# A change to a kernel

A Trainium2 kernel in raw Bass. Each change is traced through the code before it is run; then its result is given, and at the end why.

## The inputs

From the reference program:

~~~python
kernel_name = 'mk_vit_tower_d1_tok_img768_r4_37714f'
~~~

The reference program's inputs, by name, type and shape:

~~~text
x: float32 [64, 3, 112, 112]
L0_tok_ln1_g: float32 [3840]
L0_tok_ln1_b: float32 [3840]
L0_tok_w1: float32 [3840, 192]
L0_tok_b1: float32 [192]
L0_tok_ln2_g: float32 [960]
L0_tok_ln2_b: float32 [960]
L0_tok_w2: float32 [960, 192]
L0_tok_b2: float32 [192]
L0_attn_ln_g: float32 [192]
L0_attn_ln_b: float32 [192]
L0_attn_qw: float32 [192, 192]
L0_attn_qb: float32 [192]
L0_attn_kw: float32 [192, 192]
L0_attn_kb: float32 [192]
L0_attn_vw: float32 [192, 192]
L0_attn_vb: float32 [192]
L0_attn_inw: float32 [576, 192]
L0_attn_inb: float32 [576]
L0_attn_mow: float32 [192, 192]
L0_attn_mob: float32 [192]
L0_attn_ow: float32 [192, 192]
L0_attn_ob: float32 [192]
L0_ffn_norm1_w: float32 [192]
L0_ffn_norm1_b: float32 [192]
L0_ffn_qkv_w: float32 [576, 192]
L0_ffn_qkv_b: float32 [576]
L0_ffn_proj_w: float32 [192, 192]
L0_ffn_proj_b: float32 [192]
L0_ffn_norm2_w: float32 [192]
L0_ffn_norm2_b: float32 [192]
L0_ffn_w_gate: float32 [192, 8]
L0_ffn_W1: float32 [8, 192, 768]
L0_ffn_b1: float32 [8, 768]
L0_ffn_W2: float32 [8, 768, 192]
L0_ffn_b2: float32 [8, 192]
~~~

## The kernel

This version passes the check below. Parts that the changes do not touch are left out, as marked.

~~~python
from contextlib import ExitStack
import concourse.bass as bass
from concourse import mybir
F32 = mybir.dt.float32
BF16 = mybir.dt.bfloat16
I32 = mybir.dt.int32
U32 = mybir.dt.uint32
ALU = mybir.AluOpType
ACT = mybir.ActivationFunctionType
X = mybir.AxisListType.X
P = 128
B = 64
G = 7
T = G * G
D = 192
H2 = D // 2
EPS = 1e-5
CELL = 16
NC = 8
CH = 3
KC = CELL * CELL * CH // P
PATCH = 5 * CELL * CELL * CH
WAVE = PATCH // 4
NA = 7 * B
NB = 6 * B
WH = 6
WHD = D // WH
NWT = 11
ORDER = (0, 1, 2, 3, 4, 8, 9, 10, 5, 6, 7)
GELUS = ((48, 66), (0, 22), (22, 42), (42, 48))
POS = 66
FRONT = 0
STAT = 34
AH = 12
AHD = D // AH
NP = B // 2
E = 8
HID = 768
HC = HID // P
LOW = D - P
W1C = HID + HID // 2
ROWS = 128
NT = (2 * B * T + E * (ROWS - 1)) // ROWS
R = B * T + ROWS
DX = D + 1
NROW = E * R + ROWS
FAR = 1 << 20
TT = (T + 1) // 2
PIECES = [(q, lo, hi) for lo, hi in ((0, T - 1), (T - 1, T)) for q in range(2)]
UNIT_AT = [(1, 2, 16), (2, 1, 16), (3, 0, 32)]
C_ID = 0
C_MK = C_ID + P
C_INV = C_MK + 10
C_SIX = C_INV + 4
C_KM = C_SIX + 2
C_NH = C_KM + 6
C_EPS = C_NH + 2
C_EI = C_EPS + 2
C_VAL = C_EI + E
C_ER = C_VAL + 2
C_J = C_ER + E
C_L8 = C_J + NT
C_TRI = C_L8 + E * E
C_ROW = C_TRI + P
C_SW = C_ROW + 2 * NP
C_SC = C_SW + 6 * STAT
NCONST = C_SC + 2
def run_slots(eng, n, depth, slot, unroll=2, start=0, stop=None):
    def at(t, k, u, full):
        def item(lag):
            if not full and not 0 <= t - lag < n:
                return None
            return (t - lag, (u - lag) % unroll, k + (u - lag) // unroll)
        return item
    first = -(-(depth - 1) // unroll)
    last = n // unroll
    for t in range(start, first * unroll if stop is None else stop):
        slot(at(t, t // unroll, t % unroll, False))
    if stop is not None:
        return
    with eng.Fori(first, last) as k:
        for u in range(unroll):
            slot(at(unroll * k + u, k, u, True))
    for t in range(last * unroll, n + depth - 1):
        slot(at(t, t // unroll, t % unroll, False))
class Windows:
    def __init__(self, nc, ctx, sb, sem, A, const, ones, xnT, wqkv, colg, mowT, owT, hall, base_d, pe1, pt1, pp, s):
        self.A = A
        self.mowR = sb("mowR", [P, H2])
        self.nc, self.const, self.ones, self.xnT, self.wqkv, self.colg, self.mowT, self.owT = nc, const, ones, xnT, wqkv, colg, mowT, owT
        self.hall, self.base_d, self.pe1, self.pt1, self.pp, self.s = hall, base_d, pe1, pt1, pp, s
        own = ExitStack()
        self.prod = sb("prod", [P, 3, 3, D], to=own)
# ... lines 94 to 118 left out
        def add_up(item):
            if not item(0):
                return
            i = item(0)[0]
            if not isinstance(i, int) or i < NWT - 1:
                pool.wait_ge(self.w_prod, i + 2)
            if not isinstance(i, int) or i > 0:
                pool.wait_ge(self.o_T, i)
            pool.wait_ge(self.w_pv, i + 1)
            nc.gpsimd.tensor_tensor(self.ob[:], self.pv[:, :, 0], self.pv[:, :, 1], ALU.add)
            pool.drain()
            nc.gpsimd.tensor_tensor(self.ob[:], self.ob[:], self.pv[:, :, 2], ALU.add).then_inc(self.w_o, 1)
# ... lines 131 to 134 left out
        pe1, pt1, pp, stg = self.pe1, self.pt1, self.pp, self.stg
# ... lines 136 to 183 left out
    def stage(self, act, i, u):
        if isinstance(i, int) and i < 2:
            act.wait_ge(self.s["tok_mm"], 25)
        else:
            act.wait_ge(self.stg_used, i - 1)
        for h in range(2):
            src = self.xnT[:, h, FRONT + 6 * ORDER[i]:FRONT + 6 * ORDER[i] + 6, :].rearrange("p (w s) b -> p s w b", s=3)
            last = self.nc.scalar.activation(self.stg[0:H2, u, h].rearrange("p s (w b) -> p s w b", w=2), src, ACT.Copy)
        last.then_inc(self.stg_set, 1)
    def scalar(self, act, begin):
        nc = self.nc
        pe1, pt1, pp, gall, colg = self.pe1, self.pt1, self.pp, self.gall, self.colg
        def gelu(n):
            act.drain()
            part = gall[:, :, GELUS[n][0]:GELUS[n][1]].rearrange("p h t b -> p h (t b)")
            nc.scalar.activation(part, part, ACT.Gelu).then_inc(self.gelu_set, 1)
        def qkv(i, u, s):
            if s == 0 and not (isinstance(i, int) and i < 2):
                act.wait_ge(self.qkv_free, i - 1)
            act.wait_ge(self.qkv_mm, 3 * i + s + 1)
            b = 2 * ((u + s) % 2)
            y = pp if isinstance(i, int) and i == 0 and s == 1 else pe1[:, b:b + 2]
            nc.scalar.activation(self.qkv[:, u, s].rearrange("p (n f) -> p n f", n=2), y[:, :, 0:288], ACT.Copy).then_inc(self.qkv_out, 1)
# ... lines 207 to 241 left out
    def set_ones_row(self, dve):
        self.nc.vector.memset(self.stg[H2:H2 + 1, :, 1].rearrange("p u s n -> p u (s n)"), 1.0).then_inc(self.ones_row, 1)
    def pool_tokens(self, dve, src, dst, n):
        v, xnT = self.nc.vector, self.xnT
        out = xnT[:, :, dst:dst + n, :]
        x = [xnT[:, :, src + q:src + q + 3 * n - 2:3, :] for q in range(3)]
        v.tensor_tensor(out, x[0], x[1], ALU.add)
        dve.drain()
        v.tensor_tensor(out, out, x[2], ALU.add)
        dve.drain()
        v.tensor_scalar(out, out, 1 / 3, None, ALU.mult)
    def vector(self, dve, begin):
# ... lines 254 to 299 left out
        for u in range(15):
            a, b = starts[u], starts[u + 1]
            dve.wait_ge(self.gelu_set, next(n + 1 for n in (1, 2, 3) if b - 2 < GELUS[n][1]))
            for lo, hi, src in (((0, 1, 0), (1, b, 0)) if u == 0 else ((a, b, a - 1),)):
                n = hi - lo
                last = v.tensor_tensor(acc[:, :, lo:hi], gall[:, :, src:src + n], g12[:, :, u:u + 1].to_broadcast([H2, 2, n, B]), ALU.add)
        last.then_inc(self.acc_set, 1)
    def sync(self, sp, bs_st, heads):
        for n in range(4):
            sp.wait_ge(bs_st[n], 112)
        for dst, src in ((self.mowT[:], self.A["mowT"]), (self.mowR[:], self.A["mowR"]), (self.owT[0:H2], self.A["owT"]), (self.owT[H2:H2 + 1, 1, :], self.A["ob"])):
            sp.dma_start(dst, src).then_inc(self.s["ow_ld"], 16)
        rows = self.base_d.rearrange("t (i q) d -> q t i d", q=2)
        for q in range(2):
            sp.dma_start(self.hall[q * B:q * B + T], rows[q, 0:T]).then_inc(self.s["base_ld"], 16)
            sp.dma_start(self.hall[q * B + T:(q + 1) * B], rows[q, 0:B - T]).then_inc(self.s["base_ld"], 16)
        sp.wait_ge(self.s["fold_out"], 2)
        sp.dma_start(self.accT[H2:H2 + 1, 1], self.ones[0:NP]).then_inc(self.acc_row, 16)
        sp.wait_ge(self.so_out, NWT)
        heads.load_weights(sp)
class Heads:
    def __init__(self, nc, ctx, sb, sem, A, const, ones, colg, x2, kbd, hall, wins, xs_d, yy_d, out, pe1, pt1, pp, s):
        self.nc, self.A, self.const, self.ones, self.colg, self.x2, self.kbd, self.hall = nc, A, const, ones, colg, x2, kbd, hall
        self.wins, self.xs_d, self.yy_d, self.out = wins, xs_d, yy_d, out
        self.pe1, self.pt1, self.pp, self.s = pe1, pt1, pp, s
        own = ExitStack()
        self.w1 = sb("ew1", [P, 2, W1C], to=own)
        self.b1 = sb("eb1", [P, 2, HC], to=own)
        self.xs = sb("xs", [P, 2, DX], to=own)
        self.xsT = sb("xsT", [P, 2, ROWS], to=own)
        self.hT = sb("hT", [P, 2, HC, ROWS], to=own)
        self.ys = sb("ys", [P, 2, D], to=own)
        own.close()
        self.st = sb("st", [P, 32])
        self.bn = sb("bn", [P, 2, 6])
        self.xh2 = sb("xh2", [P, D])
# ... lines 336 to 343 left out
        self.xn = sb("xn", [P, 2, D])
        self.xsrc = sb("xsrc", [P, 2, 2, DX])
        self.xnT2 = sb("xnT2", [P, 2, P])
        self.lg = sb("lg", [P, E])
# ... lines 348 to 355 left out
        self.dst = sb("dst", [P, 2, 2], I32)
        self.zero = sb("zero", [P, DX])
        self.mf = sb("mf", [P, 6, NT * E])
        self.nf = sb("nf", [P, 4, E])
        self.wqk = sb("wqk", [P, 2, 3 * D])
        self.wproj = sb("wproj", [P, 2, D])
        self.wgate = sb("wgate", [P, 2, E])
        self.n2 = sb("n2", [P, 2, 2])
        self.gates = sb("gates", [P, NP, 2])
        self.egs = sb("egs", [P, NP])
        self.rn = sb("rn", [P, NP, 2])
        self.meta = sb("meta", [1, 3, NT], I32)
        self.w1s = sb("w1s", [P, E, W1C])
        self.w2s = sb("w2s", [P, E, HC * D])
        self.b1s = sb("b1s", [P, E, HC])
        self.b2s = sb("b2s", [P, E, D])
        self.xdum = sb("xdum", [P, 2])
        self.yixs = sb("yixs", [P, NT], I32)
        self.yix = sb("yix", [P, 2], I32)
        self.yl = x2[:].rearrange("p (a i k) d -> p a i k d", a=4, i=4)
        self.a_var, self.a_r, self.a_x, self.a_xh, self.a_T, self.a_xT = sem("a_var"), sem("a_r"), sem("a_x"), sem("a_xh"), sem("a_T"), sem("a_xT")
        self.a_kk, self.a_qkv, self.a_q, self.a_v, self.a_k, self.b_s, self.b_sub = sem("a_kk"), sem("a_qkv"), sem("a_q"), sem("a_v"), sem("a_k"), sem("b_s"), sem("b_sub")
        self.b_ex, self.b_pT, self.b_pTo, self.b_pv, self.b_on = sem("b_ex"), sem("b_pT"), sem("b_pTo"), sem("b_pv"), sem("b_on")
        self.c_T, self.c_out, self.c_proj, self.c_var, self.c_r = sem("c_T"), sem("c_out"), sem("c_proj"), sem("c_var"), sem("c_r")
        self.c_x, self.c_nT, self.d_out, self.d_lg, self.d_oh = sem("c_x"), sem("c_nT"), sem("d_out"), sem("d_lg"), sem("d_oh")
        self.d_rank, self.d_eg, self.d_dst, self.d_src = sem("d_rank"), sem("d_eg"), sem("d_dst"), sem("d_src")
        self.pad_set, self.mix_mm, self.mix_out, self.hw_ld, self.init, self.tot, self.meta_set = sem("pad_set"), sem("mix_mm"), sem("mix_out"), sem("hw_ld"), sem("init"), sem("tot"), sem("meta_set")
        self.zero_st, self.e_T, self.e_xT, self.e_h, self.e_g = sem("zero_st"), sem("e_T"), sem("e_xT"), sem("e_h"), sem("e_g")
        self.e_y, self.e_out, self.y_free, self.dum_set = sem("e_y"), sem("e_out"), sem("y_free"), sem("dum_set")
        self.o_st, self.res_set, self.d_lgo, self.xs_used, self.o_set = sem("o_st"), sem("res_set"), sem("d_lgo"), sem("xs_used"), sem("o_set")
        self.scat = [sem("scat0"), sem("scat1")]
        self.e_w = [sem("e_w0"), sem("e_w1")]
        self.ew_ld, self.e_wc, self.y2_set = sem("ew_ld"), sem("e_wc"), sem("y2_set")
        self.e_st = [sem("e_st0"), sem("e_st1")]
        self.y_ld = [sem(f"y_ld{n}") for n in range(4)]
    def store(self, eng, n, q):
        eng.wait_ge(self.o_set, n + 1)
        for half, lo, hi in PIECES:
            if half == q:
                dst = self.out.rearrange("(i q) t d -> q t i d", q=2)[q, lo:hi, 4 * n:4 * n + 4]
                eng.dma_start(dst, self.hall[q * B + lo:q * B + hi, 4 * n:4 * n + 4]).then_inc(self.o_st, 16)
    def area(self, g):
        bank = self.pt1[:, 1] if g % 2 == 0 else self.pe1[:, 3]
        return bank[:, 0:2 * D].rearrange("p (i d) -> p i d", i=2)
    def mix(self, pe, pieces):
        mm, accT, owT = self.nc.tensor.matmul, self.wins.accT, self.wins.owT
        for g in pieces:
            if g >= 2:
                pe.wait_ge(self.mix_out, g - 1)
            for n in range(2):
                mm(self.area(g)[:, n], accT[0:H2, 0, 2 * g + n], owT[0:H2, 0], start=True, stop=False)
                last = mm(self.area(g)[:, n], accT[:, 1, 2 * g + n], owT[:, 1], start=False, stop=True)
            last.then_inc(self.mix_mm, 1)
    def mixed(self, dve, pieces):
        for g in pieces:
            dve.wait_ge(self.mix_mm, g + 1)
            rows = self.hall[:, 2 * g:2 * g + 2]
            self.nc.vector.tensor_tensor(rows, rows, self.area(g), ALU.add).then_inc(self.mix_out, 1)
    def zero_tails(self, eng, experts):
        for e in experts:
            at = eng.value_load(self.meta[0:1, 2, e:e + 1], min_val=0, max_val=E * R - ROWS)
            eng.dma_start(self.xs_d[bass.ds(at, ROWS)], self.zero[:]).then_inc(self.zero_st, 16)
    def pads(self, pool):
        for t in (self.wqk, self.wproj, self.wgate):
            pool.drain()
            self.nc.gpsimd.memset(t[H2:P].rearrange("p a f -> p (a f)"), 0.0).then_inc(self.pad_set, 1)
        pool.drain()
    def gpsimd(self, pool):
        nc, st, g = self.nc, self.st, self.nc.gpsimd
        pool.wait_ge(self.wins.qkv_free, NWT)
        self.clear(pool)
        pool.wait_ge(self.wins.so_out, NWT)
        self.pads(pool)
        eps, mhalf = self.const[:, C_EPS:C_EPS + 1], self.const[:, C_NH:C_NH + 1]
        def slot(item):
            a, c, d = item(0), item(4), item(8)
# ... lines 432 to 436 left out
            if a or c:
                lo, n = (0 if a else 1), (2 if a and c else 1)
                r = st[:, 4 + lo:4 + lo + n]
                g.tensor_tensor(r, st[:, 1 + 2 * lo:2 + 2 * lo + 2 * (n - 1):2], self.const[:, C_EPS:C_EPS + n], ALU.add)
                pool.drain()
                g.tensor_tensor(r, r, self.const[:, C_NH:C_NH + n], ALU.pow)
                pool.drain()
            if a:
                g.tensor_tensor(st[:, 6:7], st[:, 1:2], st[:, 4:5], ALU.mult)
                pool.drain()
                g.tensor_tensor(st[:, 6:7], st[:, 6:7], st[:, 4:5], ALU.mult)
                pool.drain()
                g.tensor_tensor(st[:, 6:7], st[:, 6:7], eps, ALU.add)
                pool.drain()
                g.tensor_tensor(st[:, 6:7], st[:, 6:7], mhalf, ALU.pow).then_inc(self.a_r, 1)
            if c:
                g.tensor_copy(st[:, 8:9], st[:, 5:6])
                g.tensor_scalar(st[:, 9:10], st[:, 2:3], st[:, 5:6], -1.0, ALU.mult, ALU.mult)
                pool.drain()
                g.tensor_copy(self.rn[:, bass.ds(c[0], 1), :].rearrange("p o k -> p (o k)"), st[:, 8:10]).then_inc(self.c_r, 1)
            if d:
                i, u, _ = d
                pool.wait_ge(self.d_src, i + 1)
                pool.wait_ge(self.d_dst, i + 1)
                g.tensor_copy(self.xsrc[:, u, :, D:DX], self.const[:, C_ROW:C_ROW + 2 * NP].rearrange("p (i k) -> p i k", k=2)[:, bass.ds(i, 1), :].rearrange("p o k -> p k o"))
                pool.drain()
                for k in range(2):
                    g.indirect_dma_start(self.xs_d[:, :], bass.IndirectOffsetOnAxis(ap=self.dst[:, u, k:k + 1], axis=0),
                                         self.xsrc[:, u, k], None, bounds_check=E * R - 1, oob_is_err=False).then_inc(self.scat[u], 16)
            else:
                pool.drain()
        run_slots(pool, NP, 9, slot)
        for n in range(0, NP, 8):
            g.tensor_tensor(self.hall[:, n:n + 8], self.hall[:, n:n + 8], self.x2[:, n:n + 8], ALU.add).then_inc(self.res_set, 1)
        pool.drain()
        held = self.xdum[:, 0:1], self.xdum[:, 1:2]
        def expert(item):
            if (a := item(4)):
                i, u, h = a
                pool.drain()
                pool.wait_ge(self.e_out, i + 1)
                pool.wait_ge(self.e_st[u], 16 * h)
                g.tensor_tensor(held[0], held[1], held[1], ALU.add)
                g.tensor_copy(self.yix[:, u:u + 1], self.yixs[:, bass.ds(i, 1)])
                pool.drain()
                g.indirect_dma_start(self.yy_d[:, :], bass.IndirectOffsetOnAxis(ap=self.yix[:, u:u + 1], axis=0),
                                     self.ys[:, u], None, bounds_check=2 * NP * P - 1, oob_is_err=False).then_inc(self.e_st[u], 16)
            if (b := item(1)):
                i, u, h = b
                pool.drain()
                pool.wait_ge(self.e_w[u], 16 * h + 16)
                g.tensor_tensor(held[0], held[1], held[1], ALU.add)
                g.tensor_copy(self.yixs[:, bass.ds(i, 1)], self.xs[:, u, D:DX]).then_inc(self.xs_used, 1)
        pool.wait_ge(self.dum_set, 1)
        run_slots(pool, NT, 5, expert)
    def clear(self, pool):
        g = self.nc.gpsimd
        def put(t, value):
            g.memset(t, value)
            pool.drain()
        pool.drain()
        put(self.pm[:], 0.0)
        put(self.vbd[:], 0.0)
        put(self.vbd[0:T, :, :, AHD:AHD + 1], 1.0)
        put(self.vbd[B:B + T, :, :, 2 * AHD + 1:2 * AHD + 2], 1.0)
        put(self.acc[:], 0.0)
        g.tensor_copy(self.acc[0:1], self.const[0:1, C_ER:C_ER + E])
        pool.drain()
        for t in (self.xT2, self.onT, self.qT, self.xnT2):
            put(t[H2:P].rearrange("p a n -> p (a n)"), 0.0)
        put(self.kbd[H2:P].rearrange("p m h g t -> p (m h g t)"), 0.0)
        put(self.zero[:], 0.0)
        put(self.xT2[H2:H2 + 1, 1], 1.0)
        put(self.onT[H2:H2 + 1, 1], 1.0)
        put(self.zero[:, D:DX], float(FAR))
        pool.drain().then_inc(self.init, 2)
    def vector(self, dve):
        nc, v, st, const, hall, x2 = self.nc, self.nc.vector, self.st, self.const, self.hall, self.x2
        pe1, pp = self.pe1, self.pp
        dve.drain().then_inc(self.e_T, 2)
# ... lines 517 to 522 left out
        def row(t, i):
            return t[:, bass.ds(i, 1), :].rearrange("p o d -> p (o d)")
        def slot(item):
            n0, n1, n2, n3, n6, n7 = (item(lag) and item(lag)[0] for lag in (0, 1, 2, 3, 6, 7))
            lg = self.lg
            dve.drain()
# ... lines 529 to 534 left out
            if n0 is not None:
                v.bn_stats(self.bn[:, 0], row(hall, n0))
            dve.drain()
            if n0 is not None:
                v.bn_aggr(st[:, 0:2], self.bn[:, 0]).then_inc(self.a_var, 1)
            if n2 is not None:
                dve.wait_ge(self.b_s, n2 + 1)
# ... lines 542 to 562 left out
            if n0 is not None:
                dve.wait_ge(self.a_r, n0 + 1)
                v.tensor_scalar(row(x2, n0), row(hall, n0), st[:, 0:1], st[:, 4:5], ALU.subtract, ALU.mult).then_inc(self.a_x, 1)
                if isinstance(n0, int) and n0 < 5:
                    self.mixed(dve, [3 * n0 + 1, 3 * n0 + 2] if n0 else [2, 3])
            if n7 is not None:
                u, h = item(7)[1:]
                dve.wait_ge(self.d_rank, n7 + 1)
                t = self.t8
                v.tensor_tensor(t[:, 1:3], self.oh[:], self.pt1[:, 1:2, 0:E].to_broadcast([P, 2, E]), ALU.mult)
                v.tensor_tensor(self.acc[:], self.acc[:], self.ohs[:], ALU.add)
            dve.drain()
            if n7 is not None:
                v.tensor_reduce(self.df[:], t[:, 1:3], X, ALU.add)
            if n6 is not None:
                v.tensor_tensor(self.oh[:], const[:, C_EI:C_EI + E].unsqueeze(1).to_broadcast([P, 2, E]),
                                self.idx[:].unsqueeze(2).to_broadcast([P, 2, E]), ALU.is_equal)
            dve.drain()
            if n7 is not None:
                dve.wait_ge(self.scat[u], 32 * h)
                v.tensor_scalar(self.dst[:, u], self.df[:], const[:, C_VAL + 1:C_VAL + 2], None, ALU.add).then_inc(self.d_dst, 1)
            if n6 is not None:
                v.tensor_tensor(self.ohs[:], self.oh[:, 0], self.oh[:, 1], ALU.add).then_inc(self.d_oh, 1)
            if n3 is not None:
                dve.wait_ge(self.c_r, n3)
                dve.wait_ge(self.c_proj, n3 + 1)
                v.tensor_tensor(row(x2, n3), row(x2, n3), pe1[:, 2, 256:256 + D], ALU.add)
                dve.drain()
                v.bn_stats(self.bn[:, 1], row(x2, n3))
                dve.drain()
                v.bn_aggr(st[:, 2:4], self.bn[:, 1]).then_inc(self.c_var, 1)
            o = pp[:, 1, 256:256 + AH * (AHD + 1)].rearrange("p (h d) -> p h d", h=AH)
            if n2 is not None:
                dve.wait_ge(self.b_pv, n2 + 1)
                v.reciprocal(self.mx2[:], o[:, :, AHD:AHD + 1].rearrange("p h o -> p (h o)"))
                dve.drain()
                dve.wait_ge(self.c_T, n2)
                v.tensor_tensor(self.on[:].rearrange("p (h d) -> p h d", h=AH), o[:, :, 0:AHD],
                                self.mx2[:].unsqueeze(2).to_broadcast([P, AH, AHD]), ALU.mult).then_inc(self.b_on, 1)
            if isinstance(n0, int) and 0 < n0 < 5:
                self.mixed(dve, [3 * n0 + 3])
        run_slots(dve, NP, 8, slot)
        dve.drain().then_inc(self.tot, 1)
        dve.wait_ge(self.tot, 2)
        nf, mf = self.nf, self.mf
        cnt, cnt256, nt, cum = (nf[:, n] for n in range(4))
        ge = mf[:, 0].rearrange("p (j e) -> p j e", e=E)
        js, ers = const[:, C_J:C_J + NT], const[:, C_ER:C_ER + E]
        v.tensor_tensor(cnt, pe1[:, 3, 0:E], ers, ALU.subtract)
        dve.drain()
        v.tensor_scalar(cnt256, cnt, 1 / ROWS, None, ALU.mult)
        dve.drain()
        ng = NT // 2
        gt = mf[:, 1, 0:E * ng].rearrange("p (e m) -> p e m", e=E)
        v.tensor_tensor(gt, cnt256.unsqueeze(2).to_broadcast([P, E, ng]), js[:, 0:ng].unsqueeze(1).to_broadcast([P, E, ng]), ALU.is_gt)
        dve.drain()
        v.tensor_reduce(nt, gt, X, ALU.add)
        dve.drain()
        pr = mf[:, 2, 0:E * E].rearrange("p (e f) -> p e f", e=E)
        v.tensor_tensor(pr, const[:, C_L8:C_L8 + E * E].rearrange("p (e f) -> p e f", e=E), nt.unsqueeze(1).to_broadcast([P, E, E]), ALU.mult)
        dve.drain()
        v.tensor_reduce(cum, pr, X, ALU.add)
        dve.drain()
        v.tensor_tensor(ge, js.unsqueeze(2).to_broadcast([P, NT, E]), cum.unsqueeze(1).to_broadcast([P, NT, E]), ALU.is_ge)
        dve.drain()
        te, tl = mf[:, 3, 0:NT], mf[:, 4, 0:NT]
        v.tensor_reduce(te, ge, X, ALU.add)
        v.tensor_tensor(mf[:, 5].rearrange("p (j e) -> p j e", e=E), ge, nt.unsqueeze(1).to_broadcast([P, NT, E]), ALU.mult)
        dve.drain()
        v.tensor_reduce(tl, mf[:, 5].rearrange("p (j e) -> p j e", e=E), X, ALU.add)
        dve.drain()
        v.tensor_tensor(tl, js, tl, ALU.subtract)
        dve.drain()
        v.tensor_scalar(tl, tl, float(ROWS), None, ALU.mult)
        dve.drain()
        v.scalar_tensor_tensor(tl, te, float(R), tl, ALU.mult, ALU.add)
        dve.drain()
        v.tensor_scalar(self.meta[:, 0], te[0:1], float(E - 1), None, ALU.min)
        v.tensor_scalar(self.meta[:, 1], tl[0:1], float(E * R), None, ALU.min)
        v.tensor_tensor(self.meta[:, 2, 0:E], cnt[0:1], ers[0:1], ALU.add)
        dve.drain().then_inc(self.meta_set, 1)
        dve.wait_ge(self.d_eg, NP)
        g1, g2 = self.gates[:, :, 0], self.gates[:, :, 1]
        v.tensor_scalar(g1, self.egs[:], 1.0, None, ALU.add)
        dve.drain()
        v.reciprocal(g1, g1)
        dve.drain()
        v.tensor_tensor(g2, g1, self.egs[:], ALU.mult)
        for n in range(2):
            dve.wait_ge(self.scat[n], 16 * NP)
        v.memset(self.xdum[:], 0.0).then_inc(self.dum_set, 1)
        dve.wait_ge(self.ew_ld, 16 * 4)
        def expert(item):
            if (a := item(1)):
                i, u, h = a
                e = dve.value_load(self.meta[0:1, 0, bass.ds(i, 1)], min_val=0, max_val=E - 1)
                dve.wait_ge(self.e_g, 2 * i + 2)
                v.tensor_copy(self.b1[:, u], self.b1s[:, bass.ds(e, 1), :].rearrange("p o c -> p (o c)"))
                v.tensor_copy(self.w1[:, u], self.w1s[:, bass.ds(e, 1), :].rearrange("p o f -> p (o f)"))
                dve.drain().then_inc(self.e_wc, 1)
            if (c := item(3)):
                i, u, h = c
                e = dve.value_load(self.meta[0:1, 0, bass.ds(i, 1)], min_val=0, max_val=E - 1)
                dve.wait_ge(self.e_y, i + 1)
                dve.wait_ge(self.e_st[u], 16 * h)
                v.tensor_tensor(self.ys[:, u], pp[:, u, 0:D], self.b2s[:, bass.ds(e, 1), :].rearrange("p o d -> p (o d)"), ALU.add).then_inc(self.e_out, 1)
                dve.drain().then_inc(self.y_free, 1)
        run_slots(dve, NT, 5, expert)
        dve.wait_ge(self.res_set, NP // 8)
        for n in range(NP // 4):
            dve.wait_ge(self.y_ld[n % 4], 32 * (n // 4) + 32)
            for i in range(4):
                m = 4 * n + i
                v.scalar_tensor_tensor(hall[:, m], self.yl[:, n % 4, i, 0], self.gates[:, m, 0:1], hall[:, m], ALU.mult, ALU.add)
            dve.drain()
            dve.wait_ge(self.y2_set, n + 1)
            v.tensor_tensor(hall[:, 4 * n:4 * n + 4], hall[:, 4 * n:4 * n + 4], self.yl[:, n % 4, :, 1], ALU.add).then_inc(self.o_set, 1)
    def scalar(self, act):
        nc, f, pe1, pt1, pp, colg = self.nc, self.nc.scalar.activation, self.pe1, self.pt1, self.pp, self.colg
        act.wait_ge(self.init, 2)
        def row(t, i):
            return t[:, bass.ds(i, 1), :].rearrange("p o d -> p (o d)")
        def col(i, k):
            return self.rn[:, bass.ds(i, 1), k:k + 1].rearrange("p o k -> p (o k)")
        def slot(item):
            n0, n1, n2, n3, n4, n5, n6, n7 = (item(lag) and item(lag)[0] for lag in (0, 1, 2, 3, 4, 5, 6, 7))
            if n2 is not None:
                act.wait_ge(self.b_sub, n2 + 1)
# ... lines 691 to 703 left out
            if n2 is not None:
                for k, (lo, hi) in enumerate(((4, 6), (0, 4))):
                    act.wait_ge(self.b_pT, 2 * n2 + k + 1)
                    f(self.pT[:, lo:hi].rearrange("p h n -> p (h n)"), pe1[:, k, 0:(hi - lo) * P], ACT.Copy).then_inc(self.b_pTo, 1)
            if n0 is not None:
                act.wait_ge(self.a_x, n0 + 1)
                f(self.xh2[:], self.x2[:, bass.ds(n0, 1), :].rearrange("p o d -> p (o d)"), ACT.Copy, scale=self.st[:, 6:7]).then_inc(self.a_xh, 1)
            if n4 is not None:
                act.wait_ge(self.c_r, n4 + 1)
                f(self.xn[:, item(4)[1]], row(self.x2, n4), ACT.Identity, bias=col(n4, 1), scale=col(n4, 0)).then_inc(self.c_x, 1)
            if n0 is not None:
                act.wait_ge(self.a_T, n0 + 1)
# ... lines 716 to 720 left out
                for m in range(2):
                    for e in range(2):
                        src = pp[m * B:m * B + T, 0, 256:256 + D].rearrange("p (h e d) -> p h e d", e=2, d=AHD)[:, :, e]
                        last = f(self.vbd[e * B:e * B + T, m, :, e * (AHD + 1):e * (AHD + 1) + AHD], src, ACT.Copy)
                last.then_inc(self.a_v, 1)
            if n6 is not None:
                u = item(6)[1]
                act.wait_ge(self.d_oh, n6 + 1)
                m8 = self.m8[:, u]
                f(self.egs[:, bass.ds(n6, 1)], m8[:, 0:1], ACT.Exp, bias=m8[:, 1:2], scale=-1.0).then_inc(self.d_eg, 1)
            if n7 is not None:
                u, h = item(7)[1:]
                act.wait_ge(self.scat[u], 32 * h)
                f(self.xsrc[:, u, :, 0:D], self.x2[:, bass.ds(n7, 1), :].to_broadcast([P, 2, D]), ACT.Identity, bias=col(n7, 1), scale=col(n7, 0)).then_inc(self.d_src, 1)
        run_slots(act, NP, 8, slot)
        act.wait_ge(self.meta_set, 1)
        self.zero_tails(act, range(1, E, 2))
        def expert(item):
            if not (b := item(1)):
                return
            i, u, h = b
            act.wait_ge(self.e_T, i + 3)
            for h in range(2):
                last = f(self.xsT[:, h], pt1[:, u, h * ROWS:(h + 1) * ROWS], ACT.Identity, bias=self.n2[:, h, 1:2], scale=self.n2[:, h, 0:1])
            last.then_inc(self.e_xT, 1)
        def hidden(item, part):
            if not (b := item(2)):
                return
            i, u, h = b
            if part == 0:
                act.wait_ge(self.e_wc, i + 1)
                act.wait_ge(self.y_free, i + 1)
                act.wait_ge(self.e_h, i + 1)
            for c in range(3 * part, 3 * part + 3):
                last = f(self.hT[:, u, c], pe1[:, 2 * u + c % 2, (c // 2) * ROWS:(c // 2 + 1) * ROWS], ACT.Gelu, bias=self.b1[:, u, c:c + 1])
            last.then_inc(self.e_g, 1)
        def both(item):
            hidden(item, 0)
            expert(item)
            hidden(item, 1)
        run_slots(act, NT, 5, both)
        for n in range(NP // 4):
            act.wait_ge(self.y_ld[n % 4], 32 * (n // 4) + 32)
# ... lines 764 to 770 left out
    def tensor(self, pe):
        nc, mm, T_, pe1, pt1, pp = self.nc, self.nc.tensor.matmul, self.nc.tensor.transpose, self.pe1, self.pt1, self.pp
        ident, const = self.const[:, C_ID:C_ID + P], self.const
# ... lines 774 to 778 left out
        def slot(item):
            n0, n1, n2, n3, n5, n7 = (item(lag) and item(lag)[0] for lag in (0, 1, 2, 3, 5, 7))
            if n2 is not None:
                pe.wait_ge(self.a_q, n2 + 1)
# ... lines 783 to 787 left out
                last.then_inc(self.b_s, 1)
            if n7 is not None:
                pe.wait_ge(self.d_oh, n7 + 1)
                pe.wait_ge(self.d_dst, n7)
                mm(pt1[:, 1, 0:E], self.ones[:], self.acc[:], start=True, stop=False)
                mm(pt1[:, 1, 0:E], const[:, C_TRI:C_TRI + P], self.ohs[:], start=False, stop=True).then_inc(self.d_rank, 1)
# ... lines 794 to 863 left out
        mm(pe1[:, 3, 0:E], self.ones[:], self.acc[:], start=True, stop=True).then_inc(self.tot, 1)
        pe.wait_ge(self.meta_set, 1)
        def expert(item):
            if (b := item(2)):
                i, u, h = b
                pe.wait_ge(self.e_xT, i + 1)
                pe.wait_ge(self.e_wc, i + 1)
                def chunk(n):
                    return pe1[:, 2 * u + n % 2, (n // 2) * ROWS:(n // 2 + 1) * ROWS]
                for n in range(HC):
                    mm(chunk(n), self.w1[:, u, n * P:(n + 1) * P], self.xsT[:, n % 2], start=(n < 2), stop=False, skip_group_check=True)
                for n in range(HC):
                    r = slice(LOW, P) if n % 2 == 0 else slice(0, LOW)
                    last = mm(chunk(n), self.w1[r, u, HID + (n // 2) * P:HID + (n // 2 + 1) * P], self.xsT[r, 1 - n % 2], start=False, stop=True, skip_group_check=True)
                last.then_inc(self.e_h, 1)
            if (a := item(1)):
                i, u, h = a
                pe.wait_ge(self.e_w[u], 16 * h + 16)
                T_(pt1[:, u, 0:ROWS], self.xs[:, u, 0:P], ident)
                T_(pt1[:, u, ROWS:2 * ROWS], self.xs[:, u, LOW:D], ident).then_inc(self.e_T, 1)
            if (c := item(3)):
                i, u, h = c
                e = pe.value_load(self.meta[0:1, 0, bass.ds(i, 1)], min_val=0, max_val=E - 1)
                pe.wait_ge(self.e_g, 2 * i + 6)
                pe.wait_ge(self.y_free, i + 1)
                for n in range(HC):
                    last = mm(pp[:, u, 0:D], self.hT[:, u, n], self.w2s[:, bass.ds(e, 1), n * D:(n + 1) * D].rearrange("p o d -> p (o d)"), start=(n == 0), stop=(n == HC - 1))
                last.then_inc(self.e_y, 1)
        pe.wait_ge(self.ew_ld, 16 * 4)
        run_slots(pe, NT, 5, expert)
    def load_weights(self, sp):
        A = self.A
        sp.wait_ge(self.pad_set, 3)
        for dst, src in ((self.wqk[0:H2], A["qkvT"]), (self.wqk[H2:H2 + 1, 1], A["qkvb"]), (self.wproj[0:H2], A["projT"]),
                         (self.wproj[H2:H2 + 1, 1], A["projb"]), (self.wgate[0:H2], A["wgate"]), (self.n2[:], A["n2"])):
            sp.dma_start(dst, src).then_inc(self.hw_ld, 16)
    def sync(self, sp):
        A, hall = self.A, self.hall
        sp.wait_ge(self.init, 2)
        sp.dma_start(self.xs_d[E * R:E * R + ROWS], self.zero[:]).then_inc(self.zero_st, 16)
        pad = self.yy_d.rearrange("(p i k) d -> p (i k) d", i=NP, k=2)[T:B]
        sp.dma_start(pad, self.zero[0:B - T, 0:D].unsqueeze(1).to_broadcast([B - T, 2 * NP, D])).then_inc(self.zero_st, 16)
        sp.wait_ge(self.mix_mm, NP // 2)
        for dst, src in ((self.w1s[:], A["W1"].rearrange("e p f -> p e f")), (self.w2s[:], A["W2"].rearrange("e p c d -> p e (c d)")),
                         (self.b1s[:], A["b1"].rearrange("e p c -> p e c")),
                         (self.b2s[:].rearrange("p e d -> p (e d)"), A["b2"].rearrange("e d -> (e d)").unsqueeze(0).to_broadcast([P, E * D]))):
            sp.dma_start(dst, src).then_inc(self.ew_ld, 16)
        sp.wait_ge(self.meta_set, 1)
        self.zero_tails(sp, range(0, E, 2))
        for n in range(2):
            sp.wait_ge(self.scat[n], 16 * NP)
        sp.wait_ge(self.zero_st, 16 * (E + 2))
        sp.wait_ge(self.d_eg, NP)
        def slot(item):
            i, u, h = item(0)
            at = sp.value_load(self.meta[0:1, 1, bass.ds(i, 1)], min_val=0, max_val=E * R)
            sp.wait_ge(self.e_T, i + 1)
            sp.wait_ge(self.xs_used, i + 1)
            sp.dma_start(self.xs[:, u], self.xs_d[bass.ds(at, ROWS)]).then_inc(self.e_w[u], 16)
        run_slots(sp, NT, 1, slot)
        sp.wait_ge(self.dum_set, 1)
        for n in range(2):
            sp.wait_ge(self.e_st[n], (NT + 1 - n) // 2 * 16)
        def load(n):
            for lo, hi in ((0, B + T - 1), (B + T - 1, B + T)):
                src = self.yy_d.rearrange("(p i k) d -> p i k d", i=NP, k=2)[lo:hi, 4 * n:4 * n + 4]
                sp.dma_start(self.yl[lo:hi, n % 4], src).then_inc(self.y_ld[n % 4], 16)
        for n in range(4):
            load(n)
# ... lines 933 to 937 left out
def build(nc, A, out):
    ctx = ExitStack()
    with ctx:
        def sem(name):
            return ctx.enter_context(nc.semaphore(name))
        def ps(name, shape):
            return ctx.enter_context(nc.psum_tensor(name, shape, F32))
        def sb(name, shape, dt=F32, to=None):
            return (to or ctx).enter_context(nc.sbuf_tensor(name, shape, dt))
        def dram(name, shape, dt=F32):
            return nc.dram_tensor(name, shape, dt, kind="Internal").ap()
        base_d = dram("base_d", [2 * TT, B, D])
        xs_d = dram("xs_d", [NROW, DX])
        yy_d = dram("yy_d", [NP * P * 2, D])
        const = sb("const", [P, NCONST])
# ... lines 953 to 956 left out
        e2 = ExitStack()
        x2 = sb("x2", [P, NP, D], to=e2)
        kbd = sb("kbd", [P, 2, 2, 6, T], to=e2)
        e2.close()
# ... lines 961 to 996 left out
        pe1 = ps("pe1", [P, 4, 512])
# ... lines 998 to 1014 left out
        NTOK = 25
        s = {"xh_out": xh_out, "tok_mm": tok_mm, "fold_out": fold_out, "tok_free": tok_free, "ow_ld": sem("ow_ld"), "base_ld": sem("base_ld"), "bs_set": bs_set}
        hall = sb("hall", [P, NP, D])
        mowT = sb("mowT", [P, D])
        owT = sb("owT", [H2 + 1, 2, D])
        wins = Windows(nc, ctx, sb, sem, A, const, ones, xnT, wqkv, colg, mowT, owT, hall, base_d, pe1, pt1, pp, s)
        heads = Heads(nc, ctx, sb, sem, A, const, ones, colg, x2, kbd, hall, wins, xs_d, yy_d, out, pe1, pt1, pp, s)
        block = ctx.enter_context(nc.Block())
        def tile_of(r, pos):
            if pos == 3:
                return "last", 6, 14 * r + 6, 7
            i, j = (0, pos) if pos < 3 else (1, pos - 4)
            return i, 2 * j, 14 * r + 7 * i + 2 * j, 1
        eps_col = const[:, C_EPS:C_EPS + 1]
        def minus_half(n):
            return const[:, C_NH:C_NH + n]
        def back(r, pos, lag):
            if pos >= lag:
                return r, pos - lag
            return None if isinstance(r, int) and r == 0 else (r - 1, pos + 7 - lag)
        def number(tile):
            return 7 * tile[0] + tile[1]
        def is_last(tile):
            return isinstance(tile[0], int) and tile == (3, 3)
        def tiles(eng, slot, lags, hook):
# ... lines 1040 to 1044 left out
            for pos in range(4 + lags):
                if pos == 5:
                    hook()
                def at(lag, pos=pos):
                    tile = back(3, pos, lag)
                    return tile if tile[0] < 3 or tile[1] < 4 else None
                slot(at)
        @block.sync
        def _(sp):
# ... lines 1054 to 1058 left out
            def load_x(i, b):
                if b < 2:
                    sp.dma_start(xm[:, b].rearrange("p a c n -> p a (c n)"), A["xm"][bass.ds(i, 2)].rearrange("a p f -> p a f")).then_inc(x_ld[b], 16)
                else:
                    sp.dma_start(x6[:].rearrange("p a c n -> p (a c n)"), A["x6"][bass.ds(i, 1)].rearrange("a p f -> p (a f)")).then_inc(x_ld[2], 16)
            def load_raw(i, b):
                if b < 2:
                    for src, f0, f1 in (("xwa", 0, 8 * NA), ("xwb", 8 * NA, 8 * NA + 8 * NB)):
                        sp.dma_start(raw[:, f0:f1].rearrange("p (a f) -> p a f", a=2), A[src][bass.ds(i, 2)].rearrange("a p f -> p a f")).then_inc(raw_ld, 16)
                else:
                    for f0, f1 in ((0, 2048), (2048, 3072)):
                        sp.dma_start(raw[:, f0:f1], A["xw6"][bass.ds(i, 1), :, f0:f1].rearrange("a p f -> p (a f)")).then_inc(raw_ld, 16)
            load_x(0, 0)
            for dst, src in ((w2[:], A["w2"]), (trow[:], A["tok_b"]), (colg[:], A["cols"])):
# ... lines 1073 to 1080 left out
            def pair(r):
                sp.wait_ge(wave_set, 3 * r + 2)
                load_raw(2 * r + 1, 1)
                sp.wait_ge(wave_set, 3 * r + 3)
                load_raw(2 * r + 2, 0)
                sp.wait_ge(tok_mm, 7 * r + 3)
                load_x(2 * r + 2, 0)
                sp.wait_ge(tok_mm, 7 * r + 4)
                load_x(r + 1, 2)
                sp.wait_ge(wave_set, 3 * r + 4)
                load_raw(r + 1, 2)
# ... lines 1092 to 1104 left out
        def _(act):
            def squares(u, b, loads, a):
                act.wait_ge(x_ld[b], loads)
                act.wait_ge(sq_free, 2 * u + a + 1)
                src = xm[:, b, a].rearrange("p c n -> p (c n)") if b < 2 else x6[:, 2 * a:2 * a + 2].rearrange("p q c n -> p (q c n)")
                nc.scalar.activation(sqt[:, 0:src.shape[1]], src, ACT.Square).then_inc(sq_half, 1)
                if a == 1:
                    act.wait_ge(wave_set, u + 1)
                    if isinstance(u, int) and u == 0:
                        act.wait_ge(sum_mm, 1)
                    nc.scalar.activation(wsq[:, b] if b < 2 else wsq6[:], wv[:, 1 - b] if b < 2 else wv6[:], ACT.Square).then_inc(wsq_set, 1)
            def store(tile):
                _, _, t0, dt = tile_of(*tile)
                k = tile[1] % 4
                if dt == 1:
                    act.dma_start(base_d[bass.ds(t0, 2)].rearrange("t b d -> (t b) d"), bs[:, k]).then_inc(bs_st[k], 16)
                else:
                    for q in range(2):
                        act.dma_start(base_d[bass.ds(t0 + q * dt, 1)].rearrange("t b d -> (t b) d"),
                                      bs[q * B:(q + 1) * B, k]).then_inc(bs_st[k], 16)
            def put_T(tile):
                n = number(tile)
                _, _, t0, dt = tile_of(*tile)
                act.wait_ge(xh_T, n + 1)
                for h in range(2):
                    src = pt1[0:H2, tile[1] % 2, h * P:(h + 1) * P].rearrange("p (t b) -> p t b", t=2)
                    for q in range(1 if dt == 1 else 2):
                        dst = xnT[:, h, bass.ds(FRONT + t0 + q * dt, 3 - dt if dt == 1 else 1), :]
                        last = nc.scalar.activation(dst, src if dt == 1 else src[:, q:q + 1, :], ACT.Identity,
                                                    bias=colg[:, h, 1:2], scale=colg[:, h, 0:1])
                last.then_inc(xh_out, 1)
            def stats(idx, b):
                act.wait_ge(stat_mm, idx + 1)
                nc.scalar.activation(rs[0:STAT, b], pp[0:STAT, 0, 0:NB], ACT.Copy)
                nc.scalar.activation(rs[B:B + STAT, b], pp[0:STAT, 0, B:NA], ACT.Copy).then_inc(stat_out, 1)
            def fold():
                act.wait_ge(fold_mm, 1)
                for h in range(2):
                    rows = slice(0, H2 + h)
                    nc.scalar.activation(wqkv[rows, h, 0:2 * D], pp[rows, h, 0:2 * D], ACT.Copy)
                    nc.scalar.activation(wqkv[rows, h, 2 * D:3 * D], pe1[rows, 0, h * D:(h + 1) * D], ACT.Copy).then_inc(fold_out, 1)
            act.wait_ge(w_ld, 16 * 3)
            act.wait_ge(rs_set, 1)
            squares(0, 0, 16, 0)
            squares(0, 0, 16, 1)
            squares(1, 2, 16, 0)
            def slot(at):
                if (tile := at(0)):
                    r, pos = tile
                    begin = isinstance(r, int) and tile == (0, 0)
# ... lines 1155 to 1161 left out
                    else:
# ... lines 1163 to 1168 left out
                        if pos == 6:
                            squares(3 * r + 4, 2, 16 * r + 32, 0)
                if (tile := at(2)) and not is_last(tile):
                    n, k = number(tile), tile[1] % 4
                    act.wait_ge(bs_set, n + 1)
                    nc.scalar.activation(xh[:, k], xh[:, k], ACT.Copy, scale=st1[:, k, 11:12]).then_inc(xh_set, 1)
                    store(tile)
                if (tile := at(3)) and not is_last(tile):
                    put_T(tile)
                    if isinstance(tile[0], int) and tile == (3, 0):
# ... lines 1179 to 1184 left out
        def _(pool):
# ... lines 1186 to 1203 left out
            def root(n, k):
                pool.wait_ge(var_set, n + 1)
                nc.gpsimd.tensor_tensor(st1[:, k, 12:14], st1[:, k, 4:6], minus_half(2), ALU.pow).then_inc(var_r, 1)
            def roots(n, k):
# ... lines 1208 to 1218 left out
                pool.drain()
                nc.gpsimd.tensor_tensor(st[:, 11:12], st[:, 11:12], minus_half(1), ALU.pow).then_inc(hvar_r, 1)
            pool.wait_ge(c_ld, 16)
            nc.gpsimd.memset(st1[0:1, 0, 14:15], 0.0).then_inc(sq_free, 1)
            add_squares(0, 0, 0)
            add_squares(0, 0, 1)
            def slot(at):
                if (tile := at(0)):
                    r, pos = tile
# ... lines 1228 to 1246 left out
        def _(dve):
# ... lines 1248 to 1269 left out
            def waves(u, b):
# ... lines 1271 to 1282 left out
                dve.drain().then_inc(wave_set, 1)
            def slot(at):
                t0, t1, t2 = at(0), at(1), at(2)
                if t0:
# ... lines 1287 to 1338 left out
                if t0:
                    v.tensor_scalar(st[:, 4:6], st[:, 4:6], 0.0, EPS, ALU.max, ALU.add).then_inc(var_set, 1)
                if t1 and isinstance(t1[0], int) and t1 == (3, 3):
                    wins.set_ones_row(dve)
# ... lines 1343 to 1369 left out
        def _(pe):
# ... lines 1371 to 1377 left out
            def sums2():
                pe.wait_ge(w_ld, 16 * 3)
                for n in range(8):
                    k = 64 if n == 7 else P
                    last = mm(pp[0:2, 1, 0:D], gb[0:k, :, 30 + n], w2[0:k, n], start=(n == 0), stop=(n == 7))
                last.then_inc(sum_mm, 1)
            def biases():
                pe.wait_ge(sums_set, 1)
                row = [ident[0:2, n:n + 1].to_broadcast([2, P]) for n in range(2)]
                mm(pp[:, 0, 256:256 + D], row[1], sums[:, 0], start=True, stop=False)
                mm(pp[:, 0, 256:256 + D], row[1], sums[:, 1], start=False, stop=False)
                for n in range(2):
                    mm(pp[:, 0, 256:256 + D], ones[0:1, :], trow[0:1, n], start=False, stop=(n == 1))
                mm(pp[:, 1, 0:D], row[0], sums[:, 0], start=True, stop=True)
                mm(pp[:, 1, 256:256 + D], row[0], sums[:, 1], start=True, stop=True).then_inc(bias_mm, 1)
# ... lines 1393 to 1407 left out
            def tokens(n, b, j0, k, unit, parts="mw", late=False):
                y = pe1[:, k]
                def cell(q, c):
                    if b == 2:
                        return x6[:, q, c]
                    n0 = (j0 + q % 2) * B
                    return xm[:, b, q // 2, c, n0:n0 + P]
                def cell_squares(q):
                    if b == 2:
                        return sq6[:, q]
                    n0 = (j0 + q % 2) * B
                    return sqs[:, b, q // 2, n0:n0 + P]
                def wave(rows, col, q):
                    if b == 2:
                        return col[:, q * P:(q + 1) * P]
                    n0 = (q // 2) * NA + (j0 + q % 2) * B if q < 4 else 2 * NA + (q - 4) * NB + j0 * B
                    return rows[:, 1 - b, n0:n0 + P]
# ... lines 1425 to 1470 left out
            def transpose(tile):
                n = number(tile)
                pe.wait_ge(xh_set, n + 1)
                older = back(tile[0], tile[1], (1, 3, 2, 2, 2, 2, 2)[tile[1]])
                if older:
                    pe.wait_ge(xh_out, number(older) + 1)
                for h in range(2):
                    last = nc.tensor.transpose(pt1[0:H2, tile[1] % 2, h * P:(h + 1) * P],
                                               xh[:, tile[1] % 4, h * H2:(h + 1) * H2], ident)
                last.then_inc(xh_T, 1)
            def slot(at):
                if (tile := at(0)):
                    r, pos = tile
# ... lines 1484 to 1513 left out
    rows = np.ascontiguousarray(m.transpose(0, 2, 3, 1, 4))
# ... lines 1515 to 1530 left out
    def main_rows(a):
        n = a.shape[1]
        a = a.reshape(16, 16, 5, CH, n)
        out = []
        for s in (1, 2, 3, 4, 0):
            t = a[:, :, s]
            if s == 0:
                t = np.roll(t, (8, 8), (0, 1))
            t = t.reshape(2, 8, 2, 4, 2, CH, n).transpose(0, 2, 1, 3, 4, 5, 6)
            out.append(t.reshape(P, KC, n))
        return np.ascontiguousarray(np.stack(out, 1))
# ... lines 1542 to 1562 left out
    def halves(a):
        return np.ascontiguousarray(a.reshape(2, H2, -1).transpose(1, 0, 2))
# ... lines 1565 to 1623 left out
def kernel(**inputs):
    import numpy as np
    import concourse.bacc as bacc
    from concourse.bass_utils import run_bass_kernel_spmd
    nc = bacc.Bacc("TRN2", target_bir_lowering=False, num_devices=1)
    arrays = lay_out(inputs)
    aps = {n: nc.dram_tensor(f"in_{n}", a.shape, mybir.dt.from_np(a.dtype), kind="ExternalInput").ap() for n, a in arrays.items()}
    out = nc.dram_tensor("out", (B, T, D), F32, kind="ExternalOutput").ap()
    build(nc, aps, out)
    r = run_bass_kernel_spmd(nc, [{f"in_{n}": a for n, a in arrays.items()}], core_ids=[0])
    return r.results[0]["out"]
~~~

## The check

Each version is built for the chip and then run in the instruction-level simulator with its race detector on. The run must end, and the outputs must be finite and agree with the reference within bounds. A version can fail by a data race, a semaphore race, a deadlock, NaN or inf, wrong values, a read of memory that it has not written, or a refusal by the build. The simulator fills memory that was never written with NaN and refuses most reads of bytes that still belong to an earlier tile. The race detector takes semaphore waits and drains, with what follows from them, as order. Queue order serves between TensorE's matmuls and transposes, except in the row-tile case below; on another engine it does not order a compute instruction's write after an earlier compute instruction's read, whatever the distance. It also counts as data races, when nothing orders them, two engines on one PSUM bank and 32-partition quadrant, reads included; two matmuls from different row tiles of one tiling mode into one bank and quadrant; and two Pool instructions in which different Q7 cores both read or both write the same 16 partitions, the cores being counted from each operand's start partition. A wait on an engine's compute instruction covers its earlier compute instructions. Most reads of SBUF or PSUM bytes last written under another tensor's name are refused, padding included.

## Change 1, to the kernel above

~~~diff
--- before.py
+++ after.py
@@ -370,6 +370,7 @@
         self.b1s = sb("b1s", [P, E, HC])
         self.b2s = sb("b2s", [P, E, D])
         self.xdum = sb("xdum", [P, 2])
+        self.scr = sb("scr", [P, 1])
         self.yixs = sb("yixs", [P, NT], I32)
         self.yix = sb("yix", [P, 2], I32)
         self.yl = x2[:].rearrange("p (a i k) d -> p a i k d", a=4, i=4)
@@ -380,6 +381,7 @@
         self.c_x, self.c_nT, self.d_out, self.d_lg, self.d_oh = sem("c_x"), sem("c_nT"), sem("d_out"), sem("d_lg"), sem("d_oh")
         self.d_rank, self.d_eg, self.d_dst, self.d_src = sem("d_rank"), sem("d_eg"), sem("d_dst"), sem("d_src")
         self.pad_set, self.mix_mm, self.mix_out, self.hw_ld, self.init, self.tot, self.meta_set = sem("pad_set"), sem("mix_mm"), sem("mix_out"), sem("hw_ld"), sem("init"), sem("tot"), sem("meta_set")
+        self.tails = sem("tails")
         self.zero_st, self.e_T, self.e_xT, self.e_h, self.e_g = sem("zero_st"), sem("e_T"), sem("e_xT"), sem("e_h"), sem("e_g")
         self.e_y, self.e_out, self.y_free, self.dum_set = sem("e_y"), sem("e_out"), sem("y_free"), sem("dum_set")
         self.o_st, self.res_set, self.d_lgo, self.xs_used, self.o_set = sem("o_st"), sem("res_set"), sem("d_lgo"), sem("xs_used"), sem("o_set")
@@ -458,17 +460,17 @@
                 i, u, _ = d
                 pool.wait_ge(self.d_src, i + 1)
                 pool.wait_ge(self.d_dst, i + 1)
-                g.tensor_copy(self.xsrc[:, u, :, D:DX], self.const[:, C_ROW:C_ROW + 2 * NP].rearrange("p (i k) -> p i k", k=2)[:, bass.ds(i, 1), :].rearrange("p o k -> p k o"))
-                pool.drain()
+                at = 20 + (i % 8 if isinstance(i, int) else u)
+                g.tensor_tensor(st[:, at:at + 1], eps, eps, ALU.add)
                 for k in range(2):
                     g.indirect_dma_start(self.xs_d[:, :], bass.IndirectOffsetOnAxis(ap=self.dst[:, u, k:k + 1], axis=0),
                                          self.xsrc[:, u, k], None, bounds_check=E * R - 1, oob_is_err=False).then_inc(self.scat[u], 16)
             else:
                 pool.drain()
         run_slots(pool, NP, 9, slot)
-        for n in range(0, NP, 8):
-            g.tensor_tensor(self.hall[:, n:n + 8], self.hall[:, n:n + 8], self.x2[:, n:n + 8], ALU.add).then_inc(self.res_set, 1)
         pool.drain()
+        for lo, hi in ((0, 2), (NT // 2, NP)):
+            g.tensor_tensor(self.hall[:, lo:hi], self.hall[:, lo:hi], self.x2[:, lo:hi], ALU.add)
         held = self.xdum[:, 0:1], self.xdum[:, 1:2]
         def expert(item):
             if (a := item(4)):
@@ -487,8 +489,12 @@
                 pool.wait_ge(self.e_w[u], 16 * h + 16)
                 g.tensor_tensor(held[0], held[1], held[1], ALU.add)
                 g.tensor_copy(self.yixs[:, bass.ds(i, 1)], self.xs[:, u, D:DX]).then_inc(self.xs_used, 1)
+                if (r := item(0)) and not isinstance(r[0], int) and r[1] == 0:
+                    rows = [t[:, bass.ds(r[2], 1), :].rearrange("p o d -> p (o d)") for t in (self.hall, self.x2)]
+                    g.tensor_tensor(rows[0], rows[0], rows[1], ALU.add)
         pool.wait_ge(self.dum_set, 1)
         run_slots(pool, NT, 5, expert)
+        pool.drain().then_inc(self.res_set, 1)
     def clear(self, pool):
         g = self.nc.gpsimd
         def put(t, value):
@@ -580,6 +586,7 @@
             dve.drain()
             if n7 is not None:
                 dve.wait_ge(self.scat[u], 32 * h)
+                v.tensor_copy(self.xsrc[:, u, :, D:DX], const[:, C_ROW:C_ROW + 2 * NP].rearrange("p (i k) -> p i k", k=2)[:, bass.ds(n7, 1), :].rearrange("p o k -> p k o"))
                 v.tensor_scalar(self.dst[:, u], self.df[:], const[:, C_VAL + 1:C_VAL + 2], None, ALU.add).then_inc(self.d_dst, 1)
             if n6 is not None:
                 v.tensor_tensor(self.ohs[:], self.oh[:, 0], self.oh[:, 1], ALU.add).then_inc(self.d_oh, 1)
@@ -609,6 +616,7 @@
         ge = mf[:, 0].rearrange("p (j e) -> p j e", e=E)
         js, ers = const[:, C_J:C_J + NT], const[:, C_ER:C_ER + E]
         v.tensor_tensor(cnt, pe1[:, 3, 0:E], ers, ALU.subtract)
+        v.tensor_copy(self.meta[:, 2, 0:E], pe1[0:1, 3, 0:E]).then_inc(self.tails, 1)
         dve.drain()
         v.tensor_scalar(cnt256, cnt, 1 / ROWS, None, ALU.mult)
         dve.drain()
@@ -639,7 +647,6 @@
         dve.drain()
         v.tensor_scalar(self.meta[:, 0], te[0:1], float(E - 1), None, ALU.min)
         v.tensor_scalar(self.meta[:, 1], tl[0:1], float(E * R), None, ALU.min)
-        v.tensor_tensor(self.meta[:, 2, 0:E], cnt[0:1], ers[0:1], ALU.add)
         dve.drain().then_inc(self.meta_set, 1)
         dve.wait_ge(self.d_eg, NP)
         g1, g2 = self.gates[:, :, 0], self.gates[:, :, 1]
@@ -668,7 +675,7 @@
                 v.tensor_tensor(self.ys[:, u], pp[:, u, 0:D], self.b2s[:, bass.ds(e, 1), :].rearrange("p o d -> p (o d)"), ALU.add).then_inc(self.e_out, 1)
                 dve.drain().then_inc(self.y_free, 1)
         run_slots(dve, NT, 5, expert)
-        dve.wait_ge(self.res_set, NP // 8)
+        dve.wait_ge(self.res_set, 1)
         for n in range(NP // 4):
             dve.wait_ge(self.y_ld[n % 4], 32 * (n // 4) + 32)
             for i in range(4):
@@ -733,7 +740,8 @@
                 act.wait_ge(self.scat[u], 32 * h)
                 f(self.xsrc[:, u, :, 0:D], self.x2[:, bass.ds(n7, 1), :].to_broadcast([P, 2, D]), ACT.Identity, bias=col(n7, 1), scale=col(n7, 0)).then_inc(self.d_src, 1)
         run_slots(act, NP, 8, slot)
-        act.wait_ge(self.meta_set, 1)
+        f(self.scr[:], self.const[:, C_EPS:C_EPS + 1], ACT.Gelu)
+        act.wait_ge(self.tails, 1)
         self.zero_tails(act, range(1, E, 2))
         def expert(item):
             if not (b := item(1)):
@@ -908,8 +916,9 @@
                          (self.b1s[:], A["b1"].rearrange("e p c -> p e c")),
                          (self.b2s[:].rearrange("p e d -> p (e d)"), A["b2"].rearrange("e d -> (e d)").unsqueeze(0).to_broadcast([P, E * D]))):
             sp.dma_start(dst, src).then_inc(self.ew_ld, 16)
+        sp.wait_ge(self.tails, 1)
+        self.zero_tails(sp, range(0, E, 2))
         sp.wait_ge(self.meta_set, 1)
-        self.zero_tails(sp, range(0, E, 2))
         for n in range(2):
             sp.wait_ge(self.scat[n], 16 * NP)
         sp.wait_ge(self.zero_st, 16 * (E + 2))
~~~

### Trace

1. Hunks in order.
 - `scr` [P, 1] is added to SBUF after `xdum`.
 - Semaphore `tails` is added.
 - In Pool's `slot`, the copy into `xsrc[:, u, :, D:DX]` and its drain are replaced by a dead add into `st[:, at:at+1]`.
 - The four `hall += x2` chunks become rows 0–1 and 28–31 before the expert loop. One row per pair of slots is added inside it, and `res_set` becomes one increment at the end.
 - DVE's `slot` gains the `xsrc` column copy.
 - DVE writes `meta[:, 2]` earlier, straight from PSUM `pe1` bank 3, with `tails`. The old write goes.
 - DVE waits for `res_set` 1.
 - ACT gains a dummy Gelu into `scr` and waits for `tails` in place of `meta_set`.
 - SP runs its `zero_tails` after `tails`, before `meta_set`.

2. Space and counts: `scr` is 4 bytes per partition, so no sum is needed. One more semaphore is taken of the 256 on the core, of which some are reserved.

3. Do the residual rows cover all 32? NT = (6272 + 1016)//128 = 56. `run_slots(pool, NT, 5, expert)` gives first = 2 and last = 28. The prologue is t = 0..3, the loop k = 2..27, the epilogue t = 56..59. The new add needs `not isinstance(r[0], int) and r[1] == 0`, so it runs at u = 0 only. There `r[2]` = k + 0//2 = k, giving rows 2..27. `((0, 2), (NT // 2, NP))` gives rows 0, 1 and 28..31. Every row is added exactly once. The surrounding `if (b := item(1))` is always true inside the loop.

4. Can `x2` be overwritten by `yl` loads before Pool has read it? SP loads `yl` after `e_st[n]` reaches 28·16 for both n. The last row add is k = 27, t = 54. At t = 55 the `a` branch starts with `pool.drain()`, and the scatters from there on, the last at t = 59, are issued behind that drain. The full `e_st` count therefore follows the read. Closed by that drain.

5. Can `hall` be touched too early? Pool's last `slot` (i = 31) waits for `d_dst` 32 and `d_src` 32, after DVE's final `bn_stats` of `hall` and final write of `x2`. The printed expert branches use neither `hall` nor `x2` elsewhere. DVE's final sums wait for `res_set` 1, set by `pool.drain().then_inc(self.res_set, 1)`. That drain needs `e_out` up to 56, which DVE emits before the wait, so no cycle appears. Lines 764–770 on ACT are left out; no printed line waits for `res_set` 4.

6. Does the undrained start matter? `pool.drain()` now precedes the two range adds. The next Pool work is t = 1, which begins with a drain. The rows are disjoint, and every operand starts at partition 0, so each Q7 core keeps its own partitions.

7. The `xsrc` column on DVE. The write comes after `dve.wait_ge(self.scat[u], 32 * h)`. Slot u receives two scatters of 16 per use, so 32·h means all h earlier uses have landed: for n7 = 0 that is 0, for n7 = 2 it is 32, for n7 = 31 (h = 15) it is 480. The write-after-DMA-read is ordered. `d_dst` is incremented by the following `tensor_scalar`, and a wait on it covers the copy. Pool waits for `d_dst` i + 1 before the scatter. ACT writes columns 0:D only. Source and output are both [P, 2, 1] fp32 in SBUF, legal on DVE.

8. The dead add on Pool. `st` has 32 columns, and `at` is 20 or 21 in the loop and 20 + i % 8 in the epilogue. Depth 9 gives loop t = 8..31 and epilogue t = 32..39, with i = 24..31 mapped to columns 20..27. Do undrained writes meet? Loop slots contain the `a`/`c` drains, and t = 32..35 contain the `c` drains. Slots 36..39 have none, but they use the fresh columns 24..27. No column is written twice without a drain between. Lines 432–436 are left out; the printed uses of `st` stop at column 9.

9. The lost drain elsewhere in `slot`. After `c`, the copy into `rn` reads `st[:, 8:10]`. The next slot writes `st[:, 4:6]` first and rewrites columns 8–9 only after two drains. `st[:, 5:6]` was read before the drain that precedes the `rn` copy. No write meets an undrained read.

10. `st` after the attention phase. `own.close()` comes just before `st`, so `st` probably lies on `w1`. DVE writes `w1[:, 0]` at its expert t = 1. Is Pool's last dead add, column 27, ordered before that? DVE waits for `scat[n]` at 16·NP = 512, raised by scatters that Pool issues after each add, including the one at i = 31. No drain lies between that add and its scatter. The Trainium skill says SWDGE descriptors are produced by Q7 cores, that the SDMA engines finish separately, and that consecutive Pool instructions are no barrier between cores. On the check's rule that a wait on an engine's compute instruction covers its earlier compute instructions, the scatter being a Pool instruction, the add is covered. This closes on that rule alone and is the weakest link.

11. `meta` row 2. The old value was (`pe1` − ers) + ers, all small integers; the new one is `pe1` itself, the same number, converted to int32 in SBUF. The read has one PSUM operand on DVE and follows `tot` 2, hence PE's matmul. PE next writes bank 3 after `meta_set`, which follows this copy on DVE. No bank conflict.

12. `tails` fires on completion of that copy, and the Trainium skill states that an increment attached to the engine instruction is a completion signal. SP and ACT read row 2; DVE's later writes touch rows 0 and 1 only. The tail rows start at e·R + count, past every scattered row, and 128 rows fit because R = 3136 + 128. So earlier issue does not collide with scatters in flight.

13. ACT no longer waits for `meta_set`. Its expert code reads no `meta`. Its first `xsT` write waits for `e_T` 3, which follows PE's transpose, which follows `e_w`, which SP issues after `meta_set`. The ordering survives transitively. SP still waits for `meta_set` before `slot` reads row 1.

14. The dummy Gelu reads loaded constants and writes `scr`, which nothing reads. Input and output are [P, 1] fp32 in SBUF, with finite results.

15. Weighing: counts, coverage and waits agree everywhere printed. The riskiest new access is the undrained `st` add ahead of `w1`, a possible B. The line that closes it is `dve.wait_ge(self.scat[n], 16 * NP)`, reached through scatters queued behind the add. The forecast is a pass, with that reservation.

Verdict before the run: it passes the check (chance of passing: 66 in 100).

### Result

The version failed with a data race.

~~~text
RaceCondition: Single-core race (core 0)
WRITE(ew1) without proper synchronization with prior op WRITE(st) which is Pool instruction #714, but this WRITE is only synchronized with Pool instructions through #713.
Prior Instruction I-2508 :  PL TensorTensor wait:S[d_dst]>=28 out=[dt.float32@st_set+23:[[32, 128], [1, 1]]] in=[dt.float32@const_set+152:[[690, 128], [1, 1]], dt.float32@const_set+152:[[690, 128], [1, 1]]] op=AluOpType.add 
Current Instruction I-4353 : DVE TensorCopy out=[dt.float32@ew1_set:[[2304, 128], [1, 1152]]] in=[dt.float32@w1s_set:R[DVE_tmp_4358][[9216, 128], [1, 1152]]] 
~~~

## Trying a fix

Step 10 found it: Pool #714 is the undrained dead add into `st` column 23 (`d_dst` >= 28, so i = 27). DVE's `ew1` write is ordered only through #713. A scatter's completion does not cover that add; DVE needs a completion signal behind all the adds.

~~~diff
--- before.py
+++ after.py
@@ -469,5 +469,5 @@
                 pool.drain()
         run_slots(pool, NP, 9, slot)
-        pool.drain()
+        pool.drain().then_inc(self.res_set, 1)
         for lo, hi in ((0, 2), (NT // 2, NP)):
             g.tensor_tensor(self.hall[:, lo:hi], self.hall[:, lo:hi], self.x2[:, lo:hi], ALU.add)
@@ -658,4 +658,5 @@
         for n in range(2):
             dve.wait_ge(self.scat[n], 16 * NP)
+        dve.wait_ge(self.res_set, 1)
         v.memset(self.xdum[:], 0.0).then_inc(self.dum_set, 1)
         dve.wait_ge(self.ew_ld, 16 * 4)
@@ -676,5 +677,5 @@
                 dve.drain().then_inc(self.y_free, 1)
         run_slots(dve, NT, 5, expert)
-        dve.wait_ge(self.res_set, 1)
+        dve.wait_ge(self.res_set, 2)
         for n in range(NP // 4):
             dve.wait_ge(self.y_ld[n % 4], 32 * (n // 4) + 32)
~~~

The drain after Pool's slots covers columns 20 to 27, and DVE waits for it before `dum_set`, hence before `ew1`. The second `res_set` increment follows Pool's wait for `dum_set`, so it is ordered after DVE's first wait, and the final wait becomes 2. The first drain needs nothing that DVE does later, so no cycle appears. A second fault may still hide in left-out lines, but a pass is likely. Chance of passing: 86 in 100.

The patched version passed the check.

The run confirms that DVE's wait on Pool's drain removes the reported race; the patched version was not run on a chip. The patch cures the fault and keeps the whole change. DVE's `dum_set` and expert loop now wait for that drain. Likely another place, not run: a `pool.drain()` between the add and its scatters, which would undo part of the change.

## Why change 1 failed

The check takes waits and drains as order, and the wait on `scat` counts the landing of the scatter's DMA, not the end of the add issued before it. Before the change, the `d` branch wrote no printed `st` column, and Pool's last `st` writes came before the final `c_r` copy. Chip harm is unclear: the Trainium skill says Pool's cores run without a mutual barrier, yet DVE's copy comes much later.

The trace in hindsight. Step 10 found the right pair and closed it wrongly: "the scatter being a Pool instruction, the add is covered." It applied the check's rule, "A wait on an engine's compute instruction covers its earlier compute instructions", to `scat`, which is raised when the scatter's DMA lands. The step itself had noted that SDMA engines finish separately and that Pool instructions are no barrier between cores, then set this aside.

Listing the Pool compute increments that reach DVE before the `w1` copy would have shown it: the last is `c_r` at t = 35, issued before that slot's add. So columns 23 to 27 (i = 27 to 31) are all uncovered. The message names the first; the other four follow from the code, and no run showed them alone. Step 10 looked only at column 27.

Step 8 is right that slots 36 to 39 have no drain, but it asked only whether columns repeat within `st`, not when the adds finish relative to `ew1`. Step 15 repeats the false closing line. The `pool.drain()` after `run_slots` stood behind all of these adds but signalled nothing; in the patched version it raises `res_set`, and DVE waits for it.

To carry over. When a change adds a Pool compute write just before an indirect DMA, into a buffer whose bytes are reused, look for an increment that the reuser waits for, directly or through other engines, on that write or on a later Pool compute instruction or drain. A drain between the write and a DMA whose semaphore the reuser waits for also serves, as in step 4. Without such a drain, the DMA's own semaphore did not count as covering that write here.
